# A change to a kernel

A Trainium2 kernel in Tile for eight cores. Each change is traced through the code before it is run; then its result is given, and at the end why.

## The inputs

From the reference program:

~~~python
kernel_name = 'mk_prb_d1_jaxref_r4_2e98cc'
~~~

The reference program's inputs, by name, type and shape, before any split over the cores:

~~~text
L0_attn_x: bfloat16 [4, 1024, 256]
L0_attn_Wq: bfloat16 [256, 256]
L0_attn_bq: bfloat16 [256]
L0_attn_Wk: bfloat16 [256, 256]
L0_attn_bk: bfloat16 [256]
L0_attn_Wv: bfloat16 [256, 256]
L0_attn_bv: bfloat16 [256]
L0_ffn_Wg: bfloat16 [16, 256]
L0_ffn_We_gate: bfloat16 [16, 128, 256]
L0_ffn_We_up: bfloat16 [16, 128, 256]
L0_ffn_We_down: bfloat16 [16, 256, 128]
L0_ffn_Ws_gate: bfloat16 [512, 256]
L0_ffn_Ws_up: bfloat16 [512, 256]
L0_ffn_Ws_down: bfloat16 [256, 512]
L0_ffn_Wsg: bfloat16 [1, 256]
~~~

## The kernel

This version passes the check below.

~~~python
from concourse import mybir
import concourse.bass as bass
from concourse.replica_groups import logical_to_physical_core_id, CoreAddress
from concourse.libnrt import get_dma_mask_from_physical
BF = mybir.dt.bfloat16
F32 = mybir.dt.float32
AF = mybir.ActivationFunctionType
OP = mybir.AluOpType
AX = mybir.AxisListType
ET = mybir.EngineType
GROUPS = [list(range(8))]
ALL = ("core_a", "core_b", "hbm")
NE = 16
CAP = 32
WARM = 5
def input_shard_spec():
    return {
        "L0_attn_x": (("core_a", "core_b"), "hbm", None),
        "L0_ffn_We_gate": (ALL, None, None),
        "L0_ffn_We_up": (ALL, None, None),
        "L0_ffn_We_down": (ALL, None, None),
        "L0_ffn_Ws_gate": (("core_a", "core_b"), "hbm"),
        "L0_ffn_Ws_up": (("core_a", "core_b"), "hbm"),
        "L0_ffn_Ws_down": ("hbm", ("core_a", "core_b")),
    }
def kernel(tc, ins, outs):
    nc = tc.nc
    out = outs[0].rearrange("b t d -> (b t) d").rearrange("(r t p) d -> p r t d", r=8, p=128)
    with (
        tc.tile_pool(name="sb", bufs=1) as sb,
        tc.tile_pool(name="wk", bufs=2) as wk,
        tc.tile_pool(name="ps", bufs=1, space=bass.MemoryType.PSUM) as ps,
        tc.tile_pool(name="dr", bufs=1, space=bass.MemoryType.DRAM) as dr,
    ):
        def big():
            return ps.tile([128, 2, 512], F32, tag="big", name="big", bufs=2)
        def bigb():
            return ps.tile([128, 2, 1024], BF, tag="big", name="bigb", bufs=2)
        bank = [0]
        def one(dt=F32, b=None):
            b = bank[0] if b is None else b
            bank[0] = (b + 1) % 4
            return ps.tile([128, 512 if dt == F32 else 1024], dt, tag=f"one{b}", name=f"one{b}", bufs=1)
        def vcopy(o, i):
            nc.vector.tensor_copy(o, i)
        def acopy(o, i, scale=1.0):
            nc.scalar.activation(o, i, AF.Copy, scale=scale)
        ctx = tc.manual_schedule(engines={ET.PE, ET.Activation, ET.DVE, ET.Pool, ET.SP})
        ctx.__enter__()
        xr = sb.tile([128, 4, 256], BF, name="xr")
        wn = sb.tile([128, 15, 128], BF, name="wn")
        wq = sb.tile([128, 2, 256], BF, name="wq")
        wkk = sb.tile([128, 2, 256], BF, name="wkk")
        wv = sb.tile([128, 2, 256], BF, name="wv")
        wg = sb.tile([17, 256], BF, name="wg")
        bq = sb.tile([128, 2], BF, name="bq")
        bvb = sb.tile([128, 256], BF, name="bvb")
        xin = ins["L0_attn_x"][0].rearrange("(t p) d -> p t d", p=128)
        nc.sync.dma_start(out=xr[:, 0:2, :], in_=xin[:, 0:2, :])
        nc.scalar.dma_start(out=xr[:, 2:4, :], in_=xin[:, 2:4, :])
        nc.scalar.preload_act_table_set("natural_log_exp_and_others")
        nc.sync.dma_start(out=wkk[:], in_=ins["L0_attn_Wk"].rearrange("(k p) e -> p k e", p=128))
        nc.sync.dma_start(out=wq[:], in_=ins["L0_attn_Wq"].rearrange("(k p) e -> p k e", p=128))
        for s0, n in ((0, "L0_ffn_We_gate"), (4, "L0_ffn_We_up")):
            nc.sync.dma_start(out=wn[:, s0:s0 + 4, :].rearrange("p (e k) d -> p e (k d)", e=2),
                              in_=ins[n].rearrange("e h d -> h e d"))
        nc.sync.dma_start(out=wn[:, 8:12, :], in_=ins["L0_ffn_We_down"].rearrange("e (a p) h -> p (e a) h", p=128))
        for s0, n in ((12, "L0_ffn_Ws_gate"), (13, "L0_ffn_Ws_up"), (14, "L0_ffn_Ws_down")):
            nc.sync.dma_start(out=wn[:, s0, :], in_=ins[n][:, :])
        zer = sb.tile([128, 512], BF, name="zer")
        nc.vector.memset(zer[:], 0.0)
        ones = sb.tile([128, 128], BF, name="ones")
        nc.vector.memset(ones[:], 1.0)
        epst = sb.tile([128, 1], F32, name="epst")
        nc.vector.memset(epst[:], 1e-5)
        ident = sb.tile([128, 128], BF, name="ident")
        nc.gpsimd.memset(ident[:], 0.0)
        nc.gpsimd.affine_select(out=ident[:], in_=ident[:], compare_op=OP.not_equal, fill=1.0, base=0,
                                pattern=[[-1, 128]], channel_multiplier=1)
        nc.gpsimd.dma_start(out=wg[0:16, :], in_=ins["L0_ffn_Wg"][:, :])
        nc.gpsimd.dma_start(out=wg[16:17, :], in_=ins["L0_ffn_Wsg"][:, :])
        with nc.allow_non_contiguous_dma(reason="256 bias elements"):
            nc.gpsimd.dma_start(out=bq[:], in_=ins["L0_attn_bq"].rearrange("(k p) -> p k", p=128))
        nc.gpsimd.dma_start(out=wv[:], in_=ins["L0_attn_Wv"].rearrange("(k p) e -> p k e", p=128))
        nc.gpsimd.dma_start(out=bvb[:], in_=ins["L0_attn_bv"][:].partition_broadcast(128))
        xn = [sb.tile([128, 4, 256], BF, name=f"xn{i}") for i in range(2)]
        xnT = [sb.tile([128, 2, 4, 128], BF, name=f"xnT{i}") for i in range(2)]
        xT = [sb.tile([128, 2, 2, 128], BF, name=f"xT{i}") for i in range(2)]
        mine = [sb.tile([128, n, 128], BF, name=f"mine{n}") for n in (8, 7)]
        every = [sb.tile([128, 8, n, 128], BF, name=f"every{n}") for n in (8, 7)]
        cctx = tc.collective(replica_groups=GROUPS, shared_outs=[every[0][:], every[1][:], xn[1][:], xnT[1][:]], sems=4)
        cc = cctx.__enter__()
        tri = sb.tile([128, 128], BF, name="tri")
        nc.gpsimd.memset(tri[:], 0.0)
        nc.gpsimd.affine_select(out=tri[:], in_=tri[:], compare_op=OP.is_ge, fill=1.0, base=0,
                                pattern=[[-1, 128]], channel_multiplier=1)
        neg = sb.tile([128, 128], BF, name="neg")
        nc.gpsimd.memset(neg[:], -1.0 / 256.0)
        cen = sb.tile([128, 128], BF, name="cen")
        nc.gpsimd.tensor_tensor(cen[:], ident[:], neg[:], op=OP.add)
        ioc = sb.tile([128, CAP, NE], BF, name="ioc")
        nc.gpsimd.iota(ioc[:], pattern=[[1, CAP], [0, NE]], base=0, channel_multiplier=0, allow_small_or_imprecise_dtypes=True)
        slot = sb.tile([128, 1], F32, name="slot")
        for b in range(4):
            nc.gpsimd.iota(slot[b * 32:(b + 1) * 32, :], pattern=[[0, 1]], base=0, channel_multiplier=1, allow_small_or_imprecise_dtypes=True)
        ioe = sb.tile([128, NE], F32, name="ioe")
        nc.gpsimd.iota(ioe[:], pattern=[[1, NE]], base=0, channel_multiplier=0, allow_small_or_imprecise_dtypes=True)
        def xnTf(h, m):
            return xnT[h][:, m, :, :].rearrange("p t c -> p (t c)")
        warm = big()[:, 0, :]
        for _ in range(WARM):
            nc.tensor.matmul(warm, lhsT=zer[:, 0:128], rhs=zer[:], start=True, stop=True)
        st = sb.tile([128, 4, 6], F32, name="st")
        mv = sb.tile([128, 4, 2], F32, name="mv")
        lnv = sb.tile([128, 4], F32, name="lnv")
        rstd = sb.tile([128, 4], F32, name="rstd")
        def stats(t0):
            for t in (t0, t0 + 1):
                nc.vector.bn_stats(st[:, t, :], xr[:, t, :])
            for t in (t0, t0 + 1):
                nc.vector.bn_aggr(mv[:, t, :], st[:, t, :])
            nc.scalar.activation(lnv[:, t0:t0 + 2], mv[:, t0:t0 + 2, 1], AF.Ln, bias=epst[:])
            nc.scalar.activation(rstd[:, t0:t0 + 2], lnv[:, t0:t0 + 2], AF.Exp, scale=-0.5)
        def normalise(t0):
            for t in (t0, t0 + 1):
                nc.vector.tensor_scalar(xn[0][:, t, :], xr[:, t, :], mv[:, t, 0:1], rstd[:, t:t + 1],
                                        op0=OP.subtract, op1=OP.mult)
        def transpose_pair(src, dst, t0, evac, tp=None):
            tp = one(BF)[:] if tp is None else tp
            tv = tp[:, 0:512].rearrange("p (k t c) -> p k t c", k=2, t=2)
            for t in range(2):
                for k in range(2):
                    nc.tensor.transpose(tv[:, k, t, :], src[:, t0 + t, k * 128:(k + 1) * 128], ident[:])
            if evac is not None:
                evac(dst[:, :, t0:t0 + 2, :], tv)
        def own_weights(g0, g1, evac, tp):
            tv = tp.rearrange("p (s c) -> p s c", c=128)
            for s in range(g0, g1):
                nc.tensor.transpose(tv[:, s % 8, :], wn[:, s, :], ident[:])
            if evac is not None:
                evac(mine[g0 // 8][:], tv[:, 0:g1 - g0, :])
        stats(0)
        xtp = one(BF, 0)
        transpose_pair(xr, None, 0, None, xtp[:, 0:512])
        stats(2)
        transpose_pair(xr, None, 2, None, xtp[:, 512:1024])
        pa = one()
        for m in range(2):
            for k in range(2):
                nc.tensor.matmul(pa[:, m * 256:(m + 1) * 256], lhsT=wq[:, k, m * 128:(m + 1) * 128], rhs=wkk[:, k, :],
                                 start=(k == 0), stop=(k == 1))
        amat = sb.tile([128, 2, 256], BF, name="amat")
        acopy(amat[:].rearrange("p m e -> p (m e)"), pa[:], scale=1.0 / 16.0)
        normalise(0)
        normalise(2)
        xnp = [one(BF, 3), bigb()]
        transpose_pair(xn[0], xnT[0], 0, vcopy, xnp[0][:])
        pc = one(F32, 2)
        for k in range(2):
            nc.tensor.matmul(pc[:, 64 + k * 32:81 + k * 32], lhsT=wg[:, k * 128:(k + 1) * 128], rhs=ident[0:17, 0:17],
                             start=True, stop=True)
        for m in range(2):
            for k in range(2):
                nc.tensor.matmul(pc[:, m:m + 1], lhsT=wkk[:, k, m * 128:(m + 1) * 128], rhs=bq[:, k:k + 1],
                                 start=(k == 0), stop=(k == 1))
        wgT = sb.tile([128, 2, 17], BF, name="wgT")
        acopy(wgT[:], pc[:, 64:128].rearrange("p (k c) -> p k c", k=2)[:, :, 0:17])
        cvec = sb.tile([128, 2], F32, name="cvec")
        acopy(cvec[:], pc[:, 0:2], scale=1.0 / 16.0)
        transpose_pair(xn[0], xnT[0], 2, vcopy, xnp[1][:, 0, :])
        ownp = bigb()
        own_weights(0, 5, None, ownp[:, 0, :])
        for m in range(2):
            for k in range(2):
                nc.tensor.matmul(pc[:, 128 + m * 32:145 + m * 32], lhsT=(cen if m == k else neg)[:], rhs=wgT[:, k, :],
                                 start=(k == 0), stop=(k == 1))
        acopy(xT[0][:], xtp[:, 0:512].rearrange("p (k t c) -> p k t c", k=2, t=2))
        wgh = sb.tile([128, 2, 2, 17], BF, name="wgh")
        pw = pc[:, 128:192].rearrange("p (k c) -> p k c", k=2)[:, :, 0:17]
        acopy(wgh[:, 0, :, :], pw)
        vcopy(xT[1][:], xtp[:, 512:1024].rearrange("p (k t c) -> p k t c", k=2, t=2))
        nc.vector.tensor_tensor(wgh[:, 1, :, :], pw, wgh[:, 0, :, :], op=OP.subtract)
        for arm in tc.SwitchCoreId([ET.Pool], n=128):
            r = arm.logical % 8
            tgt = logical_to_physical_core_id(arm.logical - r + (r ^ 1), arm.node_id_4)
            ca = CoreAddress.from_physical(tgt)
            m = get_dma_mask_from_physical(arm.pa.phys, tgt)
            cc.remote_dma(xnT[1][:], xnT[0][:], remote_sem=cc.sems[1], pid=ca.pnc, routing_id=ca.rid, dma_engine_mask=m)
            cc.remote_dma(xn[1][:], xn[0][:], remote_sem=cc.sems[2], pid=ca.pnc, routing_id=ca.rid, dma_engine_mask=m)
        cc.wait_inc(cc.sems[1], 16, acquire=[xnT[1][:]])
        cc.wait_inc(cc.sems[2], 16, acquire=[xn[1][:]])
        pl = one(F32, 0)
        qT = sb.tile([128, 2, 512], BF, name="qT")
        for tt in range(2):
            c = slice(tt * 256, (tt + 1) * 256)
            pq = one(F32, (1, 3)[tt])
            for m in range(2):
                for k in range(2):
                    nc.tensor.matmul(pq[:, m * 256:(m + 1) * 256], lhsT=amat[:, k, m * 128:(m + 1) * 128],
                                     rhs=xnTf(0, k)[:, c], start=(k == 0), stop=(k == 1))
            for m in range(2):
                if True:
                    nc.scalar.activation(qT[:, m, c], pq[:, m * 256:(m + 1) * 256], AF.Identity, bias=cvec[:, m:m + 1])
        lgp = pl[:, 0:68].rearrange("p (t e) -> p t e", t=4)
        for t in range(4):
            for i in range(4):
                nc.tensor.matmul(lgp[:, t, :], lhsT=xT[t // 2][:, i % 2, t % 2, :], rhs=wgh[:, i // 2, i % 2, :], start=(i == 0), stop=(i == 3))
        def wgt(e, m):
            return every[0][:, e // 2, (e % 2) * 2 + m, :]
        def wut(e, m):
            return every[0][:, e // 2, 4 + (e % 2) * 2 + m, :]
        def wdt(e):
            b = (e % 2) * 2
            return every[1][:, e // 2, b:b + 2, :]
        nmx = sb.tile([128, 4], F32, name="nmx")
        rs = sb.tile([128, 4], F32, name="rs")
        rinv = sb.tile([128, 4], F32, name="rinv")
        pT = sb.tile([128, 8, 512], BF, name="pT")
        sps, pps = {}, {}
        def scores(t, h):
            if t == 0:
                sps[0, h] = one(F32, (2, 0)[h])[:]
            elif t == 3:
                sps[3, h] = one(F32, 2)[:] if h == 0 else big()
            elif h == 0:
                sps[t] = big()
            o = sps[t][:, h, :] if t in sps else (sps[t, h][:, 0, :] if (t, h) == (3, 1) else sps[t, h])
            for m in range(2):
                nc.tensor.matmul(o, lhsT=qT[:, m, t * 128:(t + 1) * 128], rhs=xnTf(h, m),
                                 start=(m == 0), stop=(m == 1))
        def rowmax(t):
            nc.vector.tensor_reduce(nmx[:, t:t + 1], sps[t][:].rearrange("p h c -> p (h c)"), axis=AX.X, op=OP.max, negate=True)
        nm2 = sb.tile([128, 4, 2], F32, name="nm2")
        def half(t, h):
            return sps[3, 1][:, 0, :] if (t, h) == (3, 1) else sps[t, h]
        def halfmax(t, h):
            nc.vector.tensor_reduce(nm2[:, t, h:h + 1], half(t, h), axis=AX.X, op=OP.max, negate=True)
        def bothmax(t):
            nc.vector.tensor_tensor(nmx[:, t:t + 1], nm2[:, t, 0:1], nm2[:, t, 1:2], op=OP.min)
        rs2 = sb.tile([128, 4, 2], F32, name="rs2")
        def expo(t):
            if t in (0, 3):
                pps[t] = [sb.tile([128, 512], BF, name=f"p{t}{h}") for h in range(2)]
                for h in range(2):
                    nc.scalar.activation(pps[t][h][:], half(t, h), AF.Exp, bias=nmx[:, t:t + 1],
                                         accum_out=rs2[:, t, h:h + 1])
                nc.gpsimd.tensor_tensor(rs[:, t:t + 1], rs2[:, t, 0:1], rs2[:, t, 1:2], op=OP.add)
                return
            pps[t] = wk.tile([128, 1024], BF, name="p", bufs=3)
            nc.scalar.activation(pps[t][:], sps[t][:].rearrange("p h c -> p (h c)"), AF.Exp, bias=nmx[:, t:t + 1],
                                 accum_out=rs[:, t:t + 1])
        def ptrans_mm(t, tp, kts=range(8)):
            tv = tp.rearrange("p (s c) -> p s c", c=128)
            for kt in kts:
                src = pps[t][kt // 4][:, (kt % 4) * 128:(kt % 4 + 1) * 128] if t in (0, 3) else pps[t][:, kt * 128:(kt + 1) * 128]
                nc.tensor.transpose(tv[:, kt, :], src, ident[:])
        def ptrans_evac(t, tp, evac):
            evac(pT[:, :, t * 128:(t + 1) * 128], tp.rearrange("p (s c) -> p s c", c=128))
        mx = sb.tile([128, 4, 8], F32, name="mx")
        ix = sb.tile([128, 4, 8], mybir.dt.uint32, name="ix")
        for t in range(4):
            nc.vector.max(mx[:, t, :], lgp[:, t, 0:16])
        for t in range(4):
            nc.vector.max_index(ix[:, t, :], mx[:, t, :], lgp[:, t, 0:16])
        e2 = sb.tile([128, 2, 4], F32, name="e2")
        nc.vector.tensor_tensor(e2[:, 1, :], lgp[:, :, 16], rstd[:], op=OP.mult)
        ixf = sb.tile([128, 4, 2], F32, name="ixf")
        nc.vector.tensor_copy(ixf[:], ix[:, :, 0:2])
        oh = sb.tile([128, 2, 4, 16], F32, name="oh")
        for k in range(2):
            nc.vector.tensor_tensor(oh[:, k, :, :], ioe[:].unsqueeze(1).to_broadcast([128, 4, 16]),
                                    ixf[:, :, k:k + 1].to_broadcast([128, 4, 16]), op=OP.is_equal)
        sel = sb.tile([128, 4, 16], BF, name="sel")
        nc.vector.tensor_tensor(sel[:], oh[:, 0, :, :], oh[:, 1, :, :], op=OP.add)
        nc.gpsimd.tensor_tensor(e2[:, 0, :], mx[:, :, 1], mx[:, :, 0], op=OP.subtract)
        nc.gpsimd.tensor_tensor(e2[:, 0, :], e2[:, 0, :], rstd[:], op=OP.mult)
        nc.gpsimd.tensor_scalar(e2[:, 1, :], e2[:, 1, :], -1.0, 80.0, op0=OP.mult, op1=OP.min)
        far = sb.tile([128, 4, 16], F32, name="far")
        nc.gpsimd.tensor_scalar(far[:], sel[:], -1000.0, 1000.0, op0=OP.mult, op1=OP.add)
        wvT = sb.tile([128, 2, 256], BF, name="wvT")
        wvp = one(BF, 1)[:, 0:512].rearrange("p (s c) -> p s c", c=128)
        for m in range(2):
            for k in range(2):
                nc.tensor.transpose(wvp[:, m * 2 + k, :], wv[:, k, m * 128:(m + 1) * 128], ident[:])
        acopy(wvT[:].rearrange("p m (k c) -> p (m k) c", k=2), wvp)
        own_weights(5, 8, None, ownp[:, 0, :])
        own_weights(8, 15, None, ownp[:, 1, :])
        acopy(mine[0][:], ownp[:, 0, :].rearrange("p (s c) -> p s c", c=128))
        acopy(mine[1][:], ownp[:, 1, 0:896].rearrange("p (s c) -> p s c", c=128))
        scores(0, 0)
        for i in range(2):
            inc = cc.remote_dma_broadcast_einops(
                every[i][:].rearrange("p r s c -> p r (s c)"), mine[i][:].rearrange("p s c -> p (s c)"),
                remote_sem=cc.sems[(0, 3)[i]], repeat="R p f -> S p R f")
            cc.wait_inc(cc.sems[(0, 3)[i]], inc, acquire=[every[i][:]])
        nc.scalar.activation(e2[:], e2[:], AF.Exp)
        halfmax(0, 0)
        scores(0, 1)
        prk = one(F32, 3)
        nc.tensor.matmul(prk[:, 0:64], lhsT=tri[:], rhs=sel[:].rearrange("p t e -> p (t e)"), start=True, stop=True)
        nc.tensor.matmul(prk[:, 64:128], lhsT=ones[:], rhs=sel[:].rearrange("p t e -> p (t e)"), start=True, stop=True)
        rg = sb.tile([128, 4, 32], BF, name="rg")
        rk, gat = rg[:, :, 0:16], rg[:, :, 16:32]
        cctx.__exit__(None, None, None)
        inv = sb.tile([128, 2, 4], F32, name="inv")
        nc.gpsimd.tensor_scalar(inv[:], e2[:], 1.0, None, op0=OP.add)
        xb = sb.tile([128, 4, 256], F32, name="xb")
        nc.gpsimd.tensor_tensor(xb[:], xr[:], bvb[:].unsqueeze(1).to_broadcast([128, 4, 256]), op=OP.add)
        scores(1, 0)
        scores(1, 1)
        w2 = sb.tile([128, 4], F32, name="w2")
        class Disp:
            def __init__(self, tag):
                self.gm = wk.tile([128, 4, CAP, 16], BF, name=tag + "gm", bufs=1)
                self.xgT = wk.tile([128, 2, 16, 4, CAP], BF, name=tag + "xgT", bufs=1)
                self.gT = wk.tile([128, 4, 512], BF, name=tag + "gT", bufs=1)
                self.ysb = wk.tile([128, 4, 4, 256], BF, name=tag + "ysb", bufs=1)
            def onehot(self, t):
                nc.vector.tensor_tensor(self.gm[:, t, :, :], ioc[:], rk[:, t, :].unsqueeze(1).to_broadcast([128, CAP, 16]),
                                        op=OP.is_equal)
            def gather_one(self, t, m, px):
                nc.tensor.matmul(px[:].rearrange("p (e s) -> p e s", e=16), lhsT=xn[0][:, t, m * 128:(m + 1) * 128],
                                 rhs=self.gm[:, t, :, :].rearrange("p s e -> p e s"), start=True, stop=True)
                return px
            def gather_mm(self, t, b):
                self.px = [self.gather_one(t, m, one(F32, b[m])) for m in range(2)]
            def evac(self, t, m, px, evac):
                evac(self.xgT[:, m, :, t, :], px[m][:].rearrange("p (e s) -> p e s", e=16))
            def spread(self):
                rT = sb.tile([128, 4, 32], BF, name="rT")
                nc.vector.transpose(rT[:].rearrange("p t c -> p (t c)"), rg[:].rearrange("p t c -> p (t c)"))
                by = dr.tile([32, 4, 4, 32], BF, name="by")
                for b in range(4):
                    nc.sync.dma_start(out=by[:, :, b, :], in_=rT[b * 32:(b + 1) * 32, :, :])
                self.sp = sb.tile([128, 2, 4, 512], BF, name="sp")
                for i in range(2):
                    src = by[i * 16:(i + 1) * 16, :, :, :].rearrange("(g e) t b c -> e g (t b c)", g=4)
                    for e in range(4):
                        nc.sync.dma_start(out=self.sp[e * 32:(e + 1) * 32, i, :, :], in_=src[e].unsqueeze(0).to_broadcast([32, 4, 512]))
            def gates(self, g):
                nc.vector.scalar_tensor_tensor(self.gT[:, g, :], self.sp[:, 0, g, :], slot[:], self.sp[:, 1, g, :],
                                               op0=OP.is_equal, op1=OP.mult)
        dd = Disp("m")
        def gate_weights():
            nc.gpsimd.tensor_tensor(w2[:], inv[:, 0, :], e2[:, 0, :], op=OP.mult)
            for k, w in ((0, inv[:, 0, :]), (1, w2[:])):
                nc.gpsimd.tensor_tensor(oh[:, k, :, :], oh[:, k, :, :], w.unsqueeze(2).to_broadcast([128, 4, 16]), op=OP.mult)
            nc.gpsimd.tensor_tensor(gat, oh[:, 0, :, :], oh[:, 1, :, :], op=OP.add)
        scores(2, 0)
        scores(2, 1)
        halfmax(0, 1)
        nc.vector.tensor_tensor(rk, prk[:, 0:64].rearrange("p (t e) -> p t e", t=4), far[:], op=OP.add)
        bothmax(0)
        expo(0)
        rowmax(1)
        expo(1)
        dd.onehot(0)
        cnt = sb.tile([1, 1], mybir.dt.int32, name="cnt")
        nc.vector.tensor_reduce(cnt[:], prk[0:1, 64:128], axis=AX.X, op=OP.max)
        rowmax(2)
        tp0 = one(BF, 1)[:]
        ptrans_mm(0, tp0, range(4))
        scores(3, 0)
        ptrans_mm(0, tp0, range(4, 8))
        dd.gather_mm(0, (3, 0))
        px0 = dd.px
        nc.vector.reciprocal(inv[:], inv[:])
        gate_weights()
        dd.onehot(1)
        dd.spread()
        ptrans_evac(0, tp0, vcopy)
        dd.evac(0, 0, px0, acopy)
        expo(2)
        dd.evac(0, 1, px0, acopy)
        scores(3, 1)
        tp1 = sps[3, 1][:, 1, :].bitcast(BF)
        ptrans_mm(1, tp1)
        ptrans_evac(1, tp1, vcopy)
        g1 = [dd.gather_one(1, 0, one(F32, 3))]
        halfmax(3, 0)
        halfmax(3, 1)
        bothmax(3)
        dd.evac(1, 0, g1, acopy)
        tp2 = one(BF, 1)[:]
        ptrans_mm(2, tp2)
        ptrans_evac(2, tp2, acopy)
        g1.append(dd.gather_one(1, 1, one(F32, 0)))
        expo(3)
        dd.onehot(2)
        dd.evac(1, 1, g1, vcopy)
        dd.onehot(3)
        yT = sb.tile([128, 2, 512], BF, name="yT")
        o1 = sb.tile([128, 4, 256], F32, name="o1")
        def yhalf(tt, evac):
            py = big()[:, 0, :]
            for m in range(2):
                for kt in range(8):
                    nc.tensor.matmul(py[:, m * 256:(m + 1) * 256], lhsT=xn[kt // 4][:, kt % 4, m * 128:(m + 1) * 128],
                                     rhs=pT[:, kt, tt * 256:(tt + 1) * 256], start=(kt == 0), stop=(kt == 7))
            evac(yT[:, :, tt * 256:(tt + 1) * 256], py.rearrange("p (m c) -> p m c", m=2))
        def zed(t, peek=False):
            pz = one()
            if peek:
                for m in range(2):
                    nc.tensor.matmul(pz[:, 256:260], lhsT=wgt(0, m), rhs=dd.xgT[:, m, 0, :, 0], start=True, stop=True)
            for m in range(2):
                nc.tensor.matmul(pz[:, 0:256], lhsT=yT[:, m, t * 128:(t + 1) * 128], rhs=wvT[:, m, :],
                                 start=(m == 0), stop=(m == 1))
            nc.vector.scalar_tensor_tensor(o1[:, t, :], pz[:, 0:256], rinv[:, t:t + 1], xb[:, t, :],
                                           op0=OP.mult, op1=OP.add)
        yhalf(0, acopy)
        dd.gather_mm(2, (2, 3))
        tp3 = one(BF, 1)[:]
        ptrans_mm(3, tp3)
        dd.evac(2, 0, dd.px, acopy)
        dd.evac(2, 1, dd.px, acopy)
        ptrans_evac(3, tp3, vcopy)
        g3 = [dd.gather_one(3, 0, one(F32, 0)), dd.gather_one(3, 1, big()[:, 0, :])]
        dd.evac(3, 0, g3, vcopy)
        dd.evac(3, 1, g3, acopy)
        nc.scalar.preload_act_table_set("silu_and_others")
        nc.vector.reciprocal(rinv[:], rs[:])
        bank[0] = 2
        yhalf(1, acopy)
        zed(0)
        zed(1, True)
        nover = nc.values_load(cnt[0:1, 0:1], engines=(ET.PE, ET.Activation, ET.DVE, ET.Pool, ET.SP), min_val=0, max_val=128)
        with tc.If(nover > CAP):
            gov = wk.tile([128, 4, 16], F32, name="gov", bufs=1)
            nc.vector.scalar_tensor_tensor(gov[:], rk, float(CAP) - 0.5, gat, op0=OP.is_gt, op1=OP.mult)
            fle = wk.tile([128, 16], F32, name="fle", bufs=1)
            nc.vector.tensor_reduce(fle[:], gov[:].rearrange("p t e -> p e t"), axis=AX.X, op=OP.max)
            flb = wk.tile([128, 16], BF, name="flb", bufs=1)
            nc.vector.tensor_scalar(flb[:], fle[:], 0.0, None, op0=OP.is_gt)
            pf = one()
            nc.tensor.matmul(pf[:, 0:16], lhsT=ones[:], rhs=flb[:], start=True, stop=True)
            fl = wk.tile([1, 16], F32, name="fl", bufs=1)
            nc.vector.tensor_scalar(fl[:], pf[0:1, 0:16], 0.5, None, op0=OP.is_gt)
            key = wk.tile([1, 16], F32, name="key", bufs=1)
            nc.vector.scalar_tensor_tensor(key[:], fl[:], 32.0, ioe[0:1, :], op0=OP.mult, op1=OP.subtract)
            sq = wk.tile([1, 16, 16], F32, name="sq", bufs=1)
            nc.vector.tensor_tensor(sq[:], key[:].unsqueeze(1).to_broadcast([1, 16, 16]),
                                    key[:].unsqueeze(2).to_broadcast([1, 16, 16]), op=OP.is_gt)
            pos = wk.tile([1, 16], F32, name="pos", bufs=1)
            nc.vector.tensor_reduce(pos[:], sq[:], axis=AX.X, op=OP.add)
            nc.vector.tensor_tensor(sq[:], pos[:].unsqueeze(1).to_broadcast([1, 16, 16]),
                                    ioe[0:1, :].unsqueeze(2).to_broadcast([1, 16, 16]), op=OP.is_equal)
            owner = wk.tile([1, 2, 16], F32, name="owner", bufs=1)
            nc.gpsimd.iota(owner[:, 0, :], pattern=[[1, 8], [0, 2]], base=0, channel_multiplier=0,
                           allow_small_or_imprecise_dtypes=True)
            nc.gpsimd.iota(owner[:, 1, :], pattern=[[0, 8], [1, 2]], base=0, channel_multiplier=0,
                           allow_small_or_imprecise_dtypes=True)
            lst = wk.tile([1, 3, 16], mybir.dt.int32, name="lst", bufs=1)
            for j in range(2):
                sj = wk.tile([1, 16, 16], F32, name="sj", bufs=1)
                nc.vector.tensor_tensor(sj[:], sq[:], owner[:, j, :].unsqueeze(1).to_broadcast([1, 16, 16]), op=OP.mult)
                with nc.allow_low_precision(reason="small integers"):
                    nc.vector.tensor_reduce(lst[:, j, :], sj[:], axis=AX.X, op=OP.add)
            with nc.allow_low_precision(reason="small integers"):
                nc.vector.tensor_reduce(lst[:, 2, 0:1], fl[:], axis=AX.X, op=OP.add)
            nexp = nc.values_load(lst[0:1, 2, 0:1], engines=(ET.PE, ET.Activation, ET.DVE, ET.Pool, ET.SP), min_val=0, max_val=16)
            with tc.For_i(0, nexp) as i:
                vr = nc.values_load(lst[0:1, 0, bass.ds(i, 1)], engines=(ET.DVE,), min_val=0, max_val=7)
                vq = nc.values_load(lst[0:1, 1, bass.ds(i, 1)], engines=(ET.DVE,), min_val=0, max_val=1)
                ew = wk.tile([128, 3, 256], BF, name="ew", bufs=1)
                ev0 = every[0][:].rearrange("p r (j q k) c -> p r j q (k c)", j=2, q=2)
                ev1 = every[1][:, :, 0:4, :].rearrange("p r (q k) c -> p r q (k c)", q=2)
                nc.vector.tensor_copy(ew[:, 0:2, :], ev0[:, bass.ds(vr, 1), :, bass.ds(vq, 1), :].rearrange("p r j q c -> p (r j q) c"))
                nc.vector.tensor_copy(ew[:, 2, :], ev1[:, bass.ds(vr, 1), bass.ds(vq, 1), :].rearrange("p r q c -> p (r q c)"))
                gv = wk.tile([128, 4], F32, name="gv", bufs=1)
                nc.vector.tensor_copy(gv[:], gov[:].rearrange("p t (r q) -> p t r q", q=2)[:, :, bass.ds(vr, 1), bass.ds(vq, 1)]
                                      .rearrange("p t r q -> p (t r q)"))
                gu = [one(), one()]
                for j in range(2):
                    for k in range(2):
                        nc.tensor.matmul(gu[j][:], lhsT=ew[:, j, k * 128:(k + 1) * 128], rhs=xnTf(0, k),
                                         start=(k == 0), stop=(k == 1))
                sl = wk.tile([128, 512], BF, name="sl")
                nc.scalar.activation(sl[:], gu[0][:], AF.Silu)
                hd = wk.tile([128, 512], BF, name="hd", bufs=2)
                nc.vector.tensor_tensor(hd[:], sl[:], gu[1][:], op=OP.mult)
                for tt in range(2):
                    pz = one()
                    for t in range(2):
                        c = (tt * 2 + t) * 128
                        nc.tensor.matmul(pz[:, t * 256:(t + 1) * 256], lhsT=hd[:, c:c + 128], rhs=ew[:, 2, :],
                                         start=True, stop=True)
                    for t in range(2):
                        c = tt * 2 + t
                        acc = o1 if c < 2 else xb
                        nc.vector.scalar_tensor_tensor(acc[:, c, :], pz[:, t * 256:(t + 1) * 256], gv[:, c:c + 1],
                                                       acc[:, c, :], op0=OP.mult, op1=OP.add)
        def ffn(dx, g):
            gu = big()
            for j, w in ((0, wgt), (1, wut)):
                for e in range(4):
                    for m in range(2):
                        nc.tensor.matmul(gu[:, j, e * 128:(e + 1) * 128], lhsT=w(g * 4 + e, m),
                                         rhs=dx.xgT[:, m, g * 4 + e, :, :].rearrange("p t s -> p (t s)"),
                                         start=(m == 0), stop=(m == 1))
            sl = wk.tile([128, 512], BF, name="sl")
            nc.scalar.activation(sl[:], gu[:, 0, :], AF.Silu)
            h = wk.tile([128, 4, 4, CAP], BF, name="h", bufs=3)
            nc.vector.tensor_tensor(h[:].rearrange("p e t s -> p (e t s)"), sl[:], gu[:, 1, :], op=OP.mult)
            return h
        def down(dx, h, g):
            for tt in range(2):
                pyy = one()
                for t in range(2):
                    for e in range(4):
                        nc.tensor.matmul(pyy[e * 32:(e + 1) * 32, t * 256:(t + 1) * 256], lhsT=h[:, e, tt * 2 + t, :],
                                         rhs=wdt(g * 4 + e), start=True, stop=True, tile_position=(0, e * 32))
                (acopy if tt else vcopy)(dx.ysb[:, tt * 2:tt * 2 + 2, g, :], pyy[:].rearrange("p (t d) -> p t d", t=2))
        def combine(dx, t):
            pz = one()
            for g in range(4):
                nc.tensor.matmul(pz[:, 0:256], lhsT=dx.gT[:, g, t * 128:(t + 1) * 128], rhs=dx.ysb[:, t, g, :], start=(g == 0), stop=(g == 3))
            nc.vector.tensor_tensor(o1[:, t, :], pz[:, 0:256], o1[:, t, :], op=OP.add)
        res = sb.tile([128, 4, 256], BF, name="res")
        def shared_up(t, split=True):
            if split:
                gu = [big()[:, 0, :], big()[:, 0, :]]
            else:
                both = big()
                gu = [both[:, 0, :], both[:, 1, :]]
            guv = [g.rearrange("p (i c) -> p i c", i=4) for g in gu]
            for j in range(2):
                for i in range(4):
                    for k in range(2):
                        nc.tensor.matmul(guv[j][:, i, :], lhsT=every[1][:, 2 * i + k, 4 + j, :], rhs=xnT[0][:, k, t, :],
                                         start=(k == 0), stop=(k == 1))
            sl = wk.tile([128, 512], BF, name="sl")
            nc.scalar.activation(sl[:], gu[0], AF.Silu)
            hs = wk.tile([128, 4, 128], BF, name="hs", bufs=3)
            nc.vector.tensor_tensor(hs[:].rearrange("p i c -> p (i c)"), sl[:], gu[1], op=OP.mult)
            return hs
        def shared_down(t, hs):
            pz = one()
            for i in range(4):
                nc.tensor.matmul(pz[:, 0:256], lhsT=hs[:, i, :], rhs=every[1][:, 2 * i:2 * i + 2, 6, :],
                                 start=(i == 0), stop=(i == 3))
            nc.vector.scalar_tensor_tensor(res[:, t, :], pz[:, 0:256], inv[:, 1, t:t + 1], o1[:, t, :],
                                           op0=OP.mult, op1=OP.add)
        h0 = ffn(dd, 0)
        zed(2)
        zed(3)
        dd.gates(0)
        h1 = ffn(dd, 1)
        dd.gates(1)
        h2 = ffn(dd, 2)
        dd.gates(2)
        dd.gates(3)
        down(dd, h0, 0)
        down(dd, h1, 1)
        h3 = ffn(dd, 3)
        s0 = shared_up(0, False)
        down(dd, h2, 2)
        down(dd, h3, 3)
        s1 = shared_up(1)
        combine(dd, 0)
        shared_down(0, s0)
        s2 = shared_up(2)
        combine(dd, 1)
        combine(dd, 2)
        shared_down(1, s1)
        s3 = shared_up(3)
        shared_down(2, s2)
        combine(dd, 3)
        shared_down(3, s3)
        allr = sb.tile([128, 8, 4, 256], BF, name="allr")
        def mask_of(src, dst):
            return get_dma_mask_from_physical(src, dst)
        def sem_of(t, mask):
            return t if t == 0 else 2 * t - (1 if bin(mask).count("1") == 16 else 0)
        with tc.collective(replica_groups=GROUPS, shared_outs=[allr[:]], sems=7) as cc:
            for arm in tc.SwitchCoreId([ET.Pool, ET.SP, ET.Activation], n=128):
                r = arm.logical % 8
                tgt = logical_to_physical_core_id(arm.logical - r, arm.node_id_4)
                ca = CoreAddress.from_physical(tgt)
                if r != 0:
                    m = mask_of(arm.pa.phys, tgt)
                    for t in range(4):
                        cc.remote_dma(allr[:, r, t, :], res[:, t, :], remote_sem=cc.sems[sem_of(t, m)], pid=ca.pnc,
                                      routing_id=ca.rid, dma_engine_mask=m)
                else:
                    cc.wait_entry_barrier(synchronizes=[])
                    masks = {q: mask_of(logical_to_physical_core_id(arm.logical + q, arm.node_id_4), tgt) for q in range(1, 8)}
                    for t in range(4):
                        nc.scalar.dma_start(out=out[:, 0, t, :], in_=res[:, t, :])
                    for t in range(4):
                        for sm in range(7):
                            qs = [q for q in range(1, 8) if sem_of(t, masks[q]) == sm]
                            if not qs:
                                continue
                            runs = [q for q in qs if q - 1 not in qs]
                            ends = [q + 1 for q in qs if q + 1 not in qs]
                            cc.wait_inc(cc.sems[sm], sum(bin(masks[q]).count("1") for q in qs),
                                        acquire=[allr[:, q0:q1, t, :] for q0, q1 in zip(runs, ends)])
                            for q0, q1 in zip(runs, ends):
                                nc.sync.dma_start(out=out[:, q0:q1, t, :], in_=allr[:, q0:q1, t, :])
        ctx.__exit__(None, None, None)
~~~

## The check

Each version is built for the chip and then run in the instruction-level simulator with its race detector on. The run must end, and the outputs must be finite and agree with the reference within bounds. A version can fail by a data race, a semaphore race, a deadlock, NaN or inf, wrong values, a read of memory that it has not written, or a refusal by the build. The simulator fills memory that was never written with NaN and refuses most reads of bytes that still belong to an earlier tile. Tile gives a tile its slot at its first write; tiles of one tag take their slots in the order in which the code first writes them, while other ready work may be reordered; a deadlock over slots is found when the kernel is built.

## Change 1, to the kernel above

~~~diff
--- before.py
+++ after.py
@@ -288,11 +288,12 @@
         acopy(mine[0][:], ownp[:, 0, :].rearrange("p (s c) -> p s c", c=128))
         acopy(mine[1][:], ownp[:, 1, 0:896].rearrange("p (s c) -> p s c", c=128))
         scores(0, 0)
-        for i in range(2):
+        def broadcast(i):
             inc = cc.remote_dma_broadcast_einops(
                 every[i][:].rearrange("p r s c -> p r (s c)"), mine[i][:].rearrange("p s c -> p (s c)"),
                 remote_sem=cc.sems[(0, 3)[i]], repeat="R p f -> S p R f")
             cc.wait_inc(cc.sems[(0, 3)[i]], inc, acquire=[every[i][:]])
+        broadcast(0)
         nc.scalar.activation(e2[:], e2[:], AF.Exp)
         halfmax(0, 0)
         scores(0, 1)
@@ -301,11 +302,9 @@
         nc.tensor.matmul(prk[:, 64:128], lhsT=ones[:], rhs=sel[:].rearrange("p t e -> p (t e)"), start=True, stop=True)
         rg = sb.tile([128, 4, 32], BF, name="rg")
         rk, gat = rg[:, :, 0:16], rg[:, :, 16:32]
-        cctx.__exit__(None, None, None)
         inv = sb.tile([128, 2, 4], F32, name="inv")
         nc.gpsimd.tensor_scalar(inv[:], e2[:], 1.0, None, op0=OP.add)
         xb = sb.tile([128, 4, 256], F32, name="xb")
-        nc.gpsimd.tensor_tensor(xb[:], xr[:], bvb[:].unsqueeze(1).to_broadcast([128, 4, 256]), op=OP.add)
         scores(1, 0)
         scores(1, 1)
         w2 = sb.tile([128, 4], F32, name="w2")
@@ -326,19 +325,19 @@
                 self.px = [self.gather_one(t, m, one(F32, b[m])) for m in range(2)]
             def evac(self, t, m, px, evac):
                 evac(self.xgT[:, m, :, t, :], px[m][:].rearrange("p (e s) -> p e s", e=16))
-            def spread(self):
+            def spread_out(self):
                 rT = sb.tile([128, 4, 32], BF, name="rT")
                 nc.vector.transpose(rT[:].rearrange("p t c -> p (t c)"), rg[:].rearrange("p t c -> p (t c)"))
-                by = dr.tile([32, 4, 4, 32], BF, name="by")
-                for b in range(4):
-                    nc.sync.dma_start(out=by[:, :, b, :], in_=rT[b * 32:(b + 1) * 32, :, :])
+                self.by = dr.tile([32, 4, 4, 32], BF, name="by")
+                nc.sync.dma_start(out=self.by[:].rearrange("j t b c -> b j t c"), in_=rT[:])
+            def spread_in(self):
                 self.sp = sb.tile([128, 2, 4, 512], BF, name="sp")
                 for i in range(2):
-                    src = by[i * 16:(i + 1) * 16, :, :, :].rearrange("(g e) t b c -> e g (t b c)", g=4)
+                    src = self.by[i * 16:(i + 1) * 16, :, :, :].rearrange("(g e) t b c -> e g (t b c)", g=4)
                     for e in range(4):
                         nc.sync.dma_start(out=self.sp[e * 32:(e + 1) * 32, i, :, :], in_=src[e].unsqueeze(0).to_broadcast([32, 4, 512]))
             def gates(self, g):
-                nc.vector.scalar_tensor_tensor(self.gT[:, g, :], self.sp[:, 0, g, :], slot[:], self.sp[:, 1, g, :],
+                nc.gpsimd.scalar_tensor_tensor(self.gT[:, g, :], self.sp[:, 0, g, :], slot[:], self.sp[:, 1, g, :],
                                                op0=OP.is_equal, op1=OP.mult)
         dd = Disp("m")
         def gate_weights():
@@ -353,6 +352,8 @@
         bothmax(0)
         expo(0)
         rowmax(1)
+        nc.vector.reciprocal(inv[:], inv[:])
+        gate_weights()
         expo(1)
         dd.onehot(0)
         cnt = sb.tile([1, 1], mybir.dt.int32, name="cnt")
@@ -364,10 +365,12 @@
         ptrans_mm(0, tp0, range(4, 8))
         dd.gather_mm(0, (3, 0))
         px0 = dd.px
-        nc.vector.reciprocal(inv[:], inv[:])
-        gate_weights()
+        dd.spread_out()
+        broadcast(1)
+        cctx.__exit__(None, None, None)
+        nc.gpsimd.tensor_tensor(xb[:], xr[:], bvb[:].unsqueeze(1).to_broadcast([128, 4, 256]), op=OP.add)
+        dd.spread_in()
         dd.onehot(1)
-        dd.spread()
         ptrans_evac(0, tp0, vcopy)
         dd.evac(0, 0, px0, acopy)
         expo(2)
~~~

### Trace

1. The hunks, in the diff's order.
 - The loop over `i` becomes `broadcast(i)`; only `broadcast(0)` (`every[0]`, `mine[0]`, `cc.sems[0]`) stays in place.
 - `cctx.__exit__` and the Pool add into `xb` leave their old place.
 - `spread` splits into `spread_out` (`rT`, DRAM `by`, one DMA instead of four) and `spread_in` (`sp`, eight DMAs). `gates` moves from DVE to Pool.
 - `reciprocal(inv)` and `gate_weights()` move up, after `rowmax(1)`.
 - `spread_out`, `broadcast(1)`, the exit, the `xb` add and `spread_in` come after `gather_mm(0, (3, 0))`. `onehot(1)` now follows them.
 - No tile shape, pool tag or PSUM bank changes.

2. Names. `broadcast` uses `cc`, bound by `cc = cctx.__enter__()`. The later `with ... as cc` rebinds that variable only after both calls. `gate_weights` is defined right after `dd = Disp("m")`, ahead of its new call. `w2`, `oh`, `e2`, `inv` and `rg` all exist by then. `self.by` is set in `spread_out` and read in `spread_in`, called in that order. No name is missing.

3. Semaphores. `cc.sems[(0, 3)[i]]` gives sems[0] for the first broadcast and sems[3] for the second; the pair exchange keeps 1 and 2. Could a fast peer's second broadcast satisfy a slow core's first wait? Peer data for i=1 raises sems[3], while the slow core waits on sems[0]. Each wait has one kind of increment, and each expects its own `inc`. The exit now follows the sems[3] wait, so every wait of the collective still precedes it. Early peer data into `every[1]` meets no local access: its first reads are `wdt` in `down` and the slices in `shared_up`, long after the acquire. Closed.

4. Source and first reads. `mine[1]` is written by `acopy(mine[1][:], ...)` before `broadcast(0)`, and nothing writes it again. `every[0]` is first read by `wgt(0, m)` in `zed(1, True)`, after `broadcast(0)`'s acquire. `xn[1]` and `xnT[1]` keep their acquires far above; `scores(0, 1)` already read `xnT[1]` inside the collective, so the later exit shows no new kind of read.

5. Does the moved work close a cycle between Pool, DVE and Activation? If Pool carries the waits, its order is: `broadcast(0)`, wait, `inv = e2 + 1`, the `rs` add of `expo(0)`, the five ops of `gate_weights`, `broadcast(1)`, wait, `xb`.
 - The `inv` add needs the Exp over `e2` on Activation, written just after `broadcast(0)`.
 - The `rs` add needs `expo(0)`, which needs `bothmax(0)` on DVE, printed before the moved `reciprocal`.
 - `reciprocal` on DVE needs only the `inv` add, earlier on Pool.
 - `gate_weights` needs `reciprocal`, which follows `rowmax(1)`; that needs `scores(1, 0)` and `scores(1, 1)` on PE, issued before.

 Every edge points to earlier code.

6. Across cores: sems[3] rises when all peers reach `broadcast(1)`. A peer gets there after sems[0] and its local `gate_weights`. Neither needs `every[1]` or anything after its own exit. `spread_out` is on DVE and SP and does not gate Pool. No cross-core cycle appears.

7. Hazards of the early `gate_weights`. It reads `oh` in place; `sel` was summed from `oh` long before. It writes `gat`, columns 16:32 of `rg`; `rk`, columns 0:16, is written by DVE before `bothmax(0)`. `onehot(0)` reads only `rk`. The transpose in `spread_out` reads all of `rg` after both writers in program order. `inv[:, 0, :]` is read after the reciprocal, and `inv[:, 1, t]` only in `shared_down`. Values are unchanged.

8. DVE order: `rowmax(1)`, `reciprocal`, `onehot(0)`, `cnt`, `rowmax(2)`, transpose, `onehot(1)`, the evacuation of `tp0`. PSUM bank tag `one3`: `prk` is read by `rk` and `cnt`, then `gather_mm(0, (3, 0))` reuses it. That sequence is untouched. `one1` holds `tp0` until `ptrans_evac(0, ...)`; the next user, `tp2`, is still later. PE writes its tiles in the old order.

9. The single store. Source `rT[:]` is [128, 4, 32]; destination `by` [32, 4, 4, 32] viewed as b, j, t, c is [4, 32, 4, 32]. Both hold 16384 elements. Partition p = 32b + j.
 - First: p=0 goes to by[0, t, 0, c].
 - Middle: p=37 goes to by[5, t, 1, c].
 - Last: p=127 goes to by[31, t, 3, c].

 The old four DMAs wrote `by[j, t, b, c]` from `rT[b*32 + j, t, c]`: the same map. Each destination element is named once.

10. Is that DMA legal? The two sides differ in rank. Destination steps are 32, 512, 128, 1; j and t merge, since 512 = 4 × 128, leaving [4, 128, 32]. The source is a partition dim of 128 and a contiguous run of 128. The Trainium skill's DMA page describes a DMA whose two sides' dims are split differently and takes the engine count from both slowest dims, here a common divisor of 4. It also warns that an SBUF side stepping partitions in a later dim mis-addresses; `rT[:]` keeps partitions in dim 0. The builder's own handling of unequal ranks is not printed; this remains the open risk of a refusal.

11. `spread_in` reads `by` on SP after the store on SP. Issue order alone would not do: that page says two DMAs through one engine are not ordered. `by` is a pool tile, so Tile tracks the read after write and puts in the completion wait. The store covers all of `by`, so no byte is unwritten. `sp[e*32:(e+1)*32, i]` for e=0..3 and i=0..1 fills all of `sp`.

12. `gates` on Pool. Operands `sp`, `slot`, `gT` are all SBUF, so the ban on PSUM for GpSimd is not met. `slot` is [128, 1] F32 with values 0..31 per quadrant. Could one Q7 core read another's stale write? `slot` is a pool tile, so Tile tracks the read after its writes and puts in the wait, and `sp` comes from DMA under a tracked wait. `gT` is read by `combine` on PE with a tracked dependency, after all four `gates` calls. is_equal on small integers is exact in fp32. No printed page rule forbids this op on GpSimd, though none lists it by this name either.

13. `xb` on Pool now follows the exit; its inputs `xr` and `bvb` are loaded once. Its first reader is `zed(0)`, later still, so no uninitialised read. Pool's `rs` adds for t=3 come after; `rinv` follows them.

14. Weighing. Synchronisation, values and slots all close. What stays open is builder acceptance: first the store with ranks 4 and 3, then `nc.gpsimd.scalar_tensor_tensor`. The riskiest new access is the store into `by`; its mapping closes on `self.by[:].rearrange("j t b c -> b j t c")` against p = 32b + j. The forecast is a pass, with a build refusal as the main alternative.

Verdict before the run: it passes the check (chance of passing: 66 in 100).

### Result

The version was refused by the build.

~~~text
ValueError: I-937: Engine Pool is invalid for TensorScalarPtr instruction. Must be DVE. A scalar_tensor_tensor runs only on the Vector engine (DVE), and the compiler refuses the program. Use nc.vector.scalar_tensor_tensor
~~~

## Trying a fix

The message refuses engine Pool for a TensorScalarPtr instruction and says that a scalar_tensor_tensor runs only on DVE. The one such call issued on Pool is in `gates`: change 1 turned `nc.vector.scalar_tensor_tensor(self.gT[:, g, :], ...)` into `nc.gpsimd.scalar_tensor_tensor`. Step 14 left its acceptance open without finding the refusal. The four calls `dd.gates(0)` to `dd.gates(3)` all go through that line; every other printed scalar_tensor_tensor is already on `nc.vector`. One repair is to supply an engine that accepts the comparison with `slot[:]` fused to the multiplication. Returning this line alone to DVE does so. A split into two Pool instructions would still need a pointer scalar in the first, and the message gives it no support. The earlier gate weights, the single store and the split broadcasts stay.

~~~diff
--- before.py
+++ after.py
@@ -338,5 +338,5 @@
                         nc.sync.dma_start(out=self.sp[e * 32:(e + 1) * 32, i, :, :], in_=src[e].unsqueeze(0).to_broadcast([32, 4, 512]))
             def gates(self, g):
-                nc.gpsimd.scalar_tensor_tensor(self.gT[:, g, :], self.sp[:, 0, g, :], slot[:], self.sp[:, 1, g, :],
+                nc.vector.scalar_tensor_tensor(self.gT[:, g, :], self.sp[:, 0, g, :], slot[:], self.sp[:, 1, g, :],
                                                op0=OP.is_equal, op1=OP.mult)
         dd = Disp("m")
~~~

The call is the kernel's original DVE form, with the same operands and order, so the refusal should go. DVE reaches the `gates` calls after `zed(3)`, and `sp` depends only on earlier stores and loads, so no wait cycle forms. No tile or bank is added. The refusal may have hidden a fault in the store of `rT[:]` with ranks 4 and 3, or a race around the later `broadcast(1)`; both trace cleanly, so a pass is likelier. Chance of passing: 84 in 100.

The patched version passed the check.

The run confirms the cause: with the one line of `gates` back on `nc.vector`, the build accepts the kernel and the check passes, which also settles the store of `rT[:]` with unequal ranks. The patch cures the fault and adds no order beyond the passing kernel's. It gives up the move of `gates` to Pool and keeps the rest of change 1. A split into two Pool instructions would have to use a pointer scalar in the first, as the try says. That form was not run. The patched version was not run on a chip.

## Why change 1 failed

The rule that decides the case comes from the message: a `scalar_tensor_tensor` is accepted on DVE only. It names the engine and the kind of instruction and no operand, so the SBUF placement and the shapes of `sp`, `slot` and `gT` do not matter. Before the change `nc.vector` protected the line. The build gives no program, so nothing reaches a chip.

The trace in hindsight. Step 12 went wrong. It tested memory ("all SBUF"), cores and value exactness, then closed with "No printed page rule forbids this op on GpSimd, though none lists it by this name either". That took silence as legality. The kernel before the change gives Pool only `tensor_tensor`, `tensor_scalar`, `iota`, `memset` and `affine_select` for compute, and no `scalar_tensor_tensor`. That is a strong hint, not a proof.

Step 14 did name this call as an open risk, but ranked it behind the store with unequal ranks. That store stands unchanged in the patched version, which passed, so the doubt of step 10 was no fault.

Step 5 supposed that Pool carries the `cc.wait_inc` waits, and step 6 that a peer reaches `broadcast(1)` only after sems[0]. By default such a call executes nothing and holds no engine; later accesses to the `acquire` buffers wait. The finding of no cycle in both steps still holds, with fewer edges than they listed. Step 5 also miscounted `gate_weights`, which issues four Pool ops, not five. Step 3 overlooked that `ev1` in the overflow loop reads `every[1]` before `down` does; that read too comes after the acquire, so its conclusion stands.

To carry over. When a change moves an instruction to another engine, check that the engine accepts that instruction kind, not only that it reaches the operands' memory. A `scalar_tensor_tensor` must stay on `nc.vector`.
